# Bounding the number of indirect DMAs that GpSimd keeps in flight, in the token dispatch and in the gather of expert results

A Trainium2 kernel in raw Bass, reviewed for correctness before it was run.

## The reference

~~~python
import numpy as np
import jax
import jax.numpy as jnp
def _softmax(x, axis=-1):
    return jax.nn.softmax(x, axis=axis)
def _gelu(x):
    return jax.nn.gelu(x, approximate=True)
def _silu(x):
    return jax.nn.silu(x)
def _sigmoid(x):
    return jax.nn.sigmoid(x)
def _layernorm(x, axis=-1, eps=1e-05):
    m = jnp.mean(x, axis=axis, keepdims=True)
    v = jnp.var(x, axis=axis, keepdims=True)
    return (x - m) / jnp.sqrt(v + eps)
def _scatter_add(tgt, idx, src, axis=0):
    return tgt.at[idx].add(src)
def _segment_sum(src, seg, n):
    return jax.ops.segment_sum(src, seg, n)
kernel_name = 'mk_adj_ffn_d1_adj_r2_b0073f'
def setup_inputs(seed: int=0):
    np.random.seed(seed)
    _w = jnp.asarray
    def _rec_inputs():
        import jax
        import jax.numpy as jnp
        _gk = jax.random.key(seed)
        x = -0.0002928 + 1 * jax.random.normal(jax.random.fold_in(_gk, 1), (128, 128, 128), jnp.float32)
        _a = jax.random.bernoulli(jax.random.fold_in(_gk, 2), 0.0625, (128, 128, 128))
        _a = jnp.logical_or(_a, jnp.swapaxes(_a, -1, -2))
        _a = jnp.logical_or(_a, jnp.eye(128, dtype=bool))
        _af = _a.astype(jnp.float32)
        _af = _af * jax.random.uniform(jax.random.fold_in(_gk, 3), (128, 128, 128), jnp.float32, 0.05, 1)
        adj = _af
        return (x, adj)
    x, adj = _rec_inputs()
    def _L0_gnn_setup():
        import jax, jax.numpy as jnp
        import numpy as np
        B, N, D, H = (8, 1024, 128, 512)
        RMS_EPS = 1e-06
        def _rmsnorm(h, w, eps=RMS_EPS):
            var = jnp.mean(jnp.square(h), axis=-1, keepdims=True)
            return h * jax.lax.rsqrt(var + eps) * w
        key = jax.random.key(seed)
        ks = jax.random.split(key, 5)
        x = jax.random.normal(ks[0], (B, N, D), dtype=jnp.float32)
        adjacency = jax.random.uniform(ks[1], (B, N, N), dtype=jnp.float32)
        epsilon = jnp.zeros((), dtype=jnp.float32)
        W1 = jax.random.normal(ks[2], (D, H), dtype=jnp.float32) * (1.0 / np.sqrt(D))
        b1 = jnp.zeros((H,), dtype=jnp.float32)
        rms_weight = jnp.ones((H,), dtype=jnp.float32)
        W2 = jax.random.normal(ks[3], (H, D), dtype=jnp.float32) * (1.0 / np.sqrt(H))
        b2 = jnp.zeros((D,), dtype=jnp.float32)
        return {'x': x, 'adjacency': adjacency, 'epsilon': epsilon, 'W1': W1, 'b1': b1, 'rms_weight': rms_weight, 'W2': W2, 'b2': b2}
    _L0_gnn_all = _L0_gnn_setup()
    _L0_gnn_in = {k: v for k, v in _L0_gnn_all.items() if k in ('epsilon', 'W1', 'b1', 'rms_weight', 'W2', 'b2')}
    del _L0_gnn_all
    def _L0_ffn_setup():
        import jax, jax.numpy as jnp
        import numpy as np
        B, S, H, F, E, K = (8, 2048, 128, 256, 16, 2)
        EPS = 1e-05
        key = jax.random.key(seed)
        ks = jax.random.split(key, 9)
        sc = 0.02
        return {'x': jax.random.normal(ks[0], (B, S, H), dtype=jnp.float32), 'gate_w': jax.random.normal(ks[1], (H, E), dtype=jnp.float32) * sc, 'gate_b': jnp.zeros((E,), dtype=jnp.float32), 'w1': jax.random.normal(ks[2], (E, H, F), dtype=jnp.float32) * sc, 'b1': jnp.zeros((E, F), dtype=jnp.float32), 'w2': jax.random.normal(ks[3], (E, F, H), dtype=jnp.float32) * sc, 'b2': jnp.zeros((E, H), dtype=jnp.float32), 'gamma': jnp.ones((H,), dtype=jnp.float32), 'beta': jnp.zeros((H,), dtype=jnp.float32)}
    _L0_ffn_all = _L0_ffn_setup()
    _L0_ffn_in = {k: v for k, v in _L0_ffn_all.items() if k in ('gate_w', 'gate_b', 'w1', 'b1', 'w2', 'b2', 'gamma', 'beta')}
    del _L0_ffn_all
    return {'x': x, 'adj': adj, 'L0_gnn_epsilon': _L0_gnn_in['epsilon'], 'L0_gnn_W1': _L0_gnn_in['W1'], 'L0_gnn_b1': _L0_gnn_in['b1'], 'L0_gnn_rms_weight': _L0_gnn_in['rms_weight'], 'L0_gnn_W2': _L0_gnn_in['W2'], 'L0_gnn_b2': _L0_gnn_in['b2'], 'L0_ffn_gate_w': _L0_ffn_in['gate_w'], 'L0_ffn_gate_b': _L0_ffn_in['gate_b'], 'L0_ffn_w1': _L0_ffn_in['w1'], 'L0_ffn_b1': _L0_ffn_in['b1'], 'L0_ffn_w2': _L0_ffn_in['w2'], 'L0_ffn_b2': _L0_ffn_in['b2'], 'L0_ffn_gamma': _L0_ffn_in['gamma'], 'L0_ffn_beta': _L0_ffn_in['beta']}
def reference(x, adj, L0_gnn_epsilon, L0_gnn_W1, L0_gnn_b1, L0_gnn_rms_weight, L0_gnn_W2, L0_gnn_b2, L0_ffn_gate_w, L0_ffn_gate_b, L0_ffn_w1, L0_ffn_b1, L0_ffn_w2, L0_ffn_b2, L0_ffn_gamma, L0_ffn_beta):
    import jax
    import jax.numpy as jnp
    def _L0_gnn_ref(x, adjacency, epsilon, W1, b1, rms_weight, W2, b2):
        import jax, jax.numpy as jnp
        import numpy as np
        B, N, D, H = (8, 1024, 128, 512)
        RMS_EPS = 1e-06
        def _rmsnorm(h, w, eps=RMS_EPS):
            var = jnp.mean(jnp.square(h), axis=-1, keepdims=True)
            return h * jax.lax.rsqrt(var + eps) * w
        neighbor_sum = jnp.einsum('bnm,bmd->bnd', adjacency, x)
        agg = epsilon * x + neighbor_sum
        h = jnp.einsum('bnd,dh->bnh', agg, W1) + b1
        h = jax.nn.silu(_rmsnorm(h, rms_weight))
        out = jnp.einsum('bnh,hd->bnd', h, W2) + b2
        return out
    def _L0_ffn_ref(x, gate_w, gate_b, w1, b1, w2, b2, gamma, beta):
        import jax, jax.numpy as jnp
        import numpy as np
        B, S, H, F, E, K = (8, 2048, 128, 256, 16, 2)
        EPS = 1e-05
        gate_logits = x @ gate_w + gate_b
        topk_vals, topk_idx = jax.lax.top_k(gate_logits, K)
        topk_w = jax.nn.softmax(topk_vals, axis=-1)
        h = jax.nn.relu(jnp.einsum('bsh,ehf->bsef', x, w1) + b1)
        expert_out = jnp.einsum('bsef,efh->bseh', h, w2) + b2
        sel = jnp.take_along_axis(expert_out, topk_idx[:, :, :, None], axis=2)
        moe = jnp.sum(topk_w[..., None] * sel, axis=2)
        y = x + moe
        mu = jnp.mean(y, axis=-1, keepdims=True)
        var = jnp.var(y, axis=-1, keepdims=True)
        return (y - mu) / jnp.sqrt(var + EPS) * gamma + beta
    x = x + _L0_gnn_ref(_layernorm(x, axis=-1), adj, L0_gnn_epsilon, L0_gnn_W1, L0_gnn_b1, L0_gnn_rms_weight, L0_gnn_W2, L0_gnn_b2)
    x = x + _L0_ffn_ref(_layernorm(x, axis=-1), L0_ffn_gate_w, L0_ffn_gate_b, L0_ffn_w1, L0_ffn_b1, L0_ffn_w2, L0_ffn_b2, L0_ffn_gamma, L0_ffn_beta)
    return x
_drawn_inputs = setup_inputs
def setup_inputs(seed=0):
    import zlib
    import numpy as np
    out = dict(_drawn_inputs(seed))
    spreads = {'L0_gnn_b1': (0.0, 0.302),
     'L0_gnn_rms_weight': (1.0, 0.2),
     'L0_gnn_b2': (0.0, 0.1),
     'L0_ffn_gate_b': (0.0, 0.268),
     'L0_ffn_b1': (0.0, 0.8),
     'L0_ffn_b2': (0.0, 0.281),
     'L0_ffn_gamma': (1.0, 0.2),
     'L0_ffn_beta': (0.0, 0.1)}
    factors = {'L0_ffn_w1': 3.958, 'L0_ffn_w2': 3.116}
    for name, (base, spread) in spreads.items():
        noise = np.random.default_rng([zlib.crc32(name.encode()), seed]).standard_normal(out[name].shape)
        drawn = base * np.exp(spread * noise) if base else spread * noise
        out[name] = jnp.asarray(drawn.astype(out[name].dtype))
    for name, factor in factors.items():
        out[name] = (out[name] * factor).astype(out[name].dtype)
    return out
~~~

## The kernel before

This version passed the check below.

Parts that the change does not touch are left out, as marked.

~~~python
import concourse.bass as bass
from concourse import mybir
from contextlib import ExitStack
P = 128
NB = 128
GB = 4
NG = NB // GB
D = 128
H = 512
HC = H // P
E = 16
TOPK = 2
F = 256
FC = F // P
TOK = NB * P
ROW = D + 4
TILE = 256
TH = TILE // P
CAP = TOK + TILE
RING = 3
RING2 = 6
NT = TOK * TOPK // TILE + E - 1
CAP_T = CAP // TILE
FIRST = 15
EARLY = 2 * RING2
EARLY_AT = 22
EARLY_STEP = EARLY_AT + 3
FULL_AT = 29
SEGS = (2, 4, 6, 9, 12, 15, 18, 21, 25, FULL_AT)
NS = len(SEGS) + 2
LAG = 3
MIX_FROM = max(FIRST + 4 * min(c for c in SEGS if c > g) + E - 1 + LAG - 4 * g for g in range(FULL_AT))
MIXED = (NT - MIX_FROM) // GB
RINGM = 9
BLANK = 11
PG = 4
PLACES_AT = (EARLY, 44, 52, 64, 76, 88, 100)
ROOM_M = 6
NQ = NS * E
WROW = F + FC
LN_EPS = 1e-5
RMS_EPS = 1e-6
def gnn_moe(nc, x, adj_t, eps, w1, b1, rms_w, w2, b2, gate_w, gate_b, w_exp, w2_exp, b2_exp, gamma, beta, out):
    fp32, bf16, i32, u32 = mybir.dt.float32, mybir.dt.bfloat16, mybir.dt.int32, mybir.dt.uint32
    ALU, ACT, AX = mybir.AluOpType, mybir.ActivationFunctionType, mybir.AxisListType
    dispatched = nc.dram_tensor("dispatched", [(E + 1) * CAP, ROW], fp32, kind="Internal").ap()
    results = nc.dram_tensor("results", [NT * TILE, D], fp32, kind="Internal").ap()
    r_row = nc.dram_tensor("r_row", [RING, GB, P], fp32, kind="Internal").ap()
    b2_split = nc.dram_tensor("b2_split", [3, E * D], bf16, kind="Internal").ap()
    ctx = ExitStack()
    with ctx:
        def sb(name, shape, dt=fp32):
            return ctx.enter_context(nc.sbuf_tensor(name, shape, dt))
        def sem(name):
            return ctx.enter_context(nc.semaphore(name))
        def ring_of(name, n):
            return [sem(f"{name}{k}") for k in range(n)]
        ident = sb("ident", [P, P])
        eps_ident = sb("eps_ident", [P, P])
        ones_f = sb("ones_f", [P, 1])
        ones_b = sb("ones_b", [P, P], bf16)
        before = sb("before", [P, P], bf16)
        iota_e = sb("iota_e", [P, E], i32)
        base_i = sb("base_i", [P, E], i32)
        base_e = sb("base_e", [P, E])
        iota_ti = sb("iota_ti", [P, 2], i32)
        iota_t = sb("iota_t", [P, 2])
        eps_sb = sb("eps_sb", [P, 1])
        w1_sb = sb("w1_sb", [P, H])
        w2_sb = sb("w2_sb", [P, HC, D])
        b1_sb = sb("b1_sb", [P, HC])
        rms_sb = sb("rms_sb", [P, HC])
        b2_sb = sb("b2_sb", [P, D])
        b2e_sb = sb("b2e_sb", [E, D])
        b2e_part = sb("b2e_part", [E, 3, D], bf16)
        b2e = sb("b2e", [3, E * D], bf16)
        ln_eps = sb("ln_eps", [P, 1])
        ln_eps4 = sb("ln_eps4", [P, 1])
        rms_eps = sb("rms_eps", [P, 1])
        gram = sb("gram", [P, D])
        cross = sb("cross", [P, 1])
        b1_sq = sb("b1_sq", [P, HC])
        b1_sum = sb("b1_sum", [P, 1])
        b1_norm = sb("b1_norm", [P, 1])
        gw_sb = sb("gw_sb", [P, E])
        gw2_sb = sb("gw2_sb", [P, E])
        gb_sb = sb("gb_sb", [P, E])
        gamma_sb = sb("gamma_sb", [P, D])
        beta_sb = sb("beta_sb", [P, D])
        xs = sb("xs", [P, NB, D])
        adj_sb = sb("adj_sb", [P, RING, GB, P])
        bn = sb("bn", [P, 2, RING, GB, 3])
        msv = sb("msv", [P, RING, GB])
        sd = sb("sd", [P, 3, RING, GB])
        rs = sb("rs", [P, 3, RING, GB])
        nb = sb("nb", [P, 2, RING, GB])
        xn = sb("xn", [P, RING, GB, D])
        agg = sb("agg", [P, RING, GB * P])
        work = sb("work", [P, RING, HC, GB * P])
        prod = sb("prod", [P, GB * P])
        rms_r = sb("rms_r", [GB, RING, P])
        rms_b = sb("rms_b", [P, RING, GB * P])
        rows = sb("rows", [P, RING, GB, TOPK, ROW])
        ut = sb("ut", [P, GB * P])
        lgs = sb("lgs", [P, GB, E])
        top_v = sb("top_v", [P, GB, 8])
        top_i = sb("top_i", [P, GB, 8], u32)
        hot = sb("hot", [P, GB, TOPK, E])
        cnt = sb("cnt", [P, RING, GB, E], bf16)
        carry = sb("carry", [P, RING, GB, E], bf16)
        slot_e = sb("slot_e", [P, GB, E])
        slot_m = sb("slot_m", [P, GB, TOPK, E])
        slot_f = sb("slot_f", [P, GB * TOPK])
        slot_i = sb("slot_i", [P, RING, GB * TOPK], i32)
        slots = sb("slots", [P, NG, GB * TOPK])
        place = sb("place", [P, NG, GB * TOPK], i32)
        above_i = sb("above_i", [P, E], i32)
        above = sb("above", [P, E])
        closer = sb("closer", [P, E])
        nearer = sb("nearer", [P, PG * GB * TOPK])
        t_n = sb("t_n", [P, 2, 2, E])
        tot = sb("tot", [P, E])
        hist = sb("hist", [P, FULL_AT, GB, E], bf16)
        nt_i = sb("nt_i", [P, 2, NS, E], i32)
        nt_f = sb("nt_f", [P, NS - 1, E])
        upto_t = sb("upto_t", [P, NS + 1, E])
        run = sb("run", [P, 2, NS, E // 2 + E])
        b2e_rest = run[0:E].rearrange("p q s e -> p (q s e)")[:, 0:2 * D].rearrange("p (q d) -> p q d", q=2)
        sum_t = sb("sum_t", [P, NS])
        end_t = sb("end_t", [P, NS, E])
        jump = sb("jump", [P, 2, NS, E])
        cap_t = sb("cap_t", [P, NS, E])
        fill = sb("fill", [P, 2 * E])
        iota_ef = sb("iota_ef", [P, E])
        f_m = prod[0:1, 0:2 * EARLY * E].rearrange("p (q t e) -> p q t e", q=2, e=E)
        f_s = sb("f_s", [1, 2, EARLY])
        f_r = sb("f_r", [1, EARLY])
        first_table = sb("first_table", [1, EARLY, 2], i32)
        early_c = sb("early_c", [P, 2, E])
        nt_e = sb("nt_e", [P, 2, 2, E], i32)
        nt_ef = sb("nt_ef", [P, 2, E])
        away = sb("away", [P, E])
        need = sb("need", [1, NS - 1], i32)
        need_f = sb("need_f", [1, 1])
        done_w = sb("done_w", [1, LAG])
        run2 = sb("run2", [P, 2, 3 * E])
        pick = sb("pick", [P, 2 * E])
        room = work[:, :, :, :].rearrange("p a b c -> p (a b c)")
        t_m = adj_sb[:].rearrange("p k j n -> p (k j n)")[:, 0:4 * NQ].rearrange("p (a b q) -> p a b q", a=2, b=2)
        t_s = sb("t_s", [P, 2, 2])
        t_r = sb("t_r", [P, 2])
        t_c = sb("t_c", [P, 3, 2])
        table = sb("table", [1, NT + RING2, 3], i32)
        pad_row = sb("pad_row", [1, E], i32)
        pad = sb("pad", [P, TH, ROW])
        tin = sb("tin", [P, RING2, TH, ROW])
        wts = sb("wts", [P, RING2, WROW])
        w2_all = sb("w2_all", [P, FC, E * D])
        tut = sb("tut", [P, 2, TILE])
        hid = sb("hid", [P, 2, FC, TILE])
        w1t_sb = hid[:, 0].rearrange("p c n -> p (c n)").rearrange("p (c d) -> p c d", d=D)
        gate = sb("gate", [P, 2, TH])
        tout = sb("tout", [P, RING2, TH, D])
        tout_first = room[:, 0:RING2 * TILE].rearrange("p (k a d) -> p k a d", a=TH, d=D)
        more_room = rows[:].rearrange("p k b c w -> p (k b c w)")
        n3 = adj_sb
        blank = tout[:].rearrange("p k a d -> p (k a) d")[:, 0:BLANK]
        results_by_part = results.rearrange("(p a) d -> p a d", p=P)
        g3 = xn
        o3 = agg[:].rearrange("p k (j d) -> p k j d", d=D)
        bank = [ctx.enter_context(nc.psum_tensor(f"bank{k}", [P, 512], fp32)) for k in range(8)]
        h_ps, agg_ps, out_ps, q_ps, misc_ps = bank[0:4], bank[4], bank[5], bank[6], bank[7]
        tut_ps, hid_ps, exp_ps = bank[0:2], bank[2:4], bank[4:6]
        w1_in = sem("w1_in")
# ... lines 175 to 228 left out
        place_done = sem("place_done")
        scattered = ring_of("scattered", RING)
        tot_done = sem("tot_done")
        tab = sem("tab")
# ... lines 233 to 263 left out
        over_done = sem("over_done")
        moe_in = ring_of("moe_in", RINGM)
        p_sum = sem("p_sum")
        p_bn = sem("p_bn")
# ... lines 268 to 288 left out
        def moe_of(g):
            k = g % RINGM
            part, k = (room, k) if k < ROOM_M else (more_room, k - ROOM_M)
            n = GB * TOPK * D
            return part[:, k * n:(k + 1) * n].rearrange("p (j c d) -> p j c d", j=GB, c=TOPK)
        def tiles_and_groups(eng, tile_step, post_step, tail_step):
            pipeline(eng, tile_step, EARLY, EARLY + 1, (NG - 1) // RING2, MIX_FROM, RING2)
# ... lines 296 to 303 left out
        N_MADE = 6
# ... lines 305 to 309 left out
        def _(sp):
# ... lines 311 to 321 left out
                if has(i, g):
                    k = g % RING
                    if g >= RING:
                        sp.wait_ge(agg_done, count(i, g - RING + 1))
                    sp.dma_start(adj_sb[:, k], adj_t[:, bass.ds(count(i, g, GB), GB), :]).then_inc(adj_in[k], 16)
                g = t + 1
                if has(i, g):
                    k = g % RING
                    sp.wait_ge(rb_out, count(i, g + 1))
                    sp.dma_start(r_row[k], rms_r[:, k, :]).then_inc(r_moved[k], 16)
                    sp.wait_ge(r_moved[k], count(i, g // RING + 1, 16, 1))
                    sp.dma_start(rms_b[:, k], r_row[k].rearrange("j n -> (j n)").partition_broadcast(P))\
                        .then_inc(rb_in[k], 16)
                if i is None and t == -5:
                    sp.dma_start(w2_sb[:], w2).then_inc(mid_in, 16)
                if i is None and t == 0:
                    sp.wait_ge(made2, N_MADE2)
                if has(i, t, NT * TILE // P // BLANK):
                    sp.dma_start(results_by_part[:, bass.ds(count(i, t, BLANK), BLANK), :], blank).then_inc(zeroed, 16)
            pipeline(sp, step, *P1)
            sp.wait_ge(b2_cut, 1)
            sp.dma_start(b2_split.rearrange("k (e d) -> e k d", d=D), b2e_part[:]).then_inc(b2_moved, 16)
            sp.wait_ge(b2_moved, 16)
            sp.dma_start(b2e[:], b2_split).then_inc(b2_in, 16)
            sp.wait_ge(made2, N_MADE2)
            sp.dma_start(pad_rows(E * CAP), pad[:]).then_inc(padded, 16)
            def places_of(entries, at, hi, lo=0):
                _, got = nc.values_load_multi_w_load_instructions(
                    entries[0:1, bass.ds(at, 1), lo:hi].rearrange("p t q -> p (t q)"),
                    engines=[mybir.EngineType.SP], min_val=0, max_val=E * CAP,
                    skip_runtime_bounds_check_because="the table holds rows of the tile list alone")
                return got
            def tile_load(n, row, of_w):
                k = n % RING2
                r = nc.s_assert_within(row, 0, E * CAP, skip_runtime_bounds_check_because="clamped in the tile list")
                w = nc.s_assert_within(of_w, 0, (E - 1) * P,
                                       skip_runtime_bounds_check_because="clamped in the tile list")
                sp.dma_start(tin[:, k], dispatched[bass.ds(r, TILE), :].rearrange("(a p) w -> p a w", p=P))\
                    .then_inc(tin_in[k], 16)
                sp.dma_start(wts[:, k], w_exp[bass.ds(w, P), :]).then_inc(wts_in[k], 16)
            def tile_store(n, row, of_tile):
                d = nc.s_assert_within(row, 0, (NT - 1) * TILE,
                                       skip_runtime_bounds_check_because="tiles lie densely there")
                sp.dma_start(results[bass.ds(d, TILE), :].rearrange("(a p) d -> p a d", p=P), of_tile)\
                    .then_inc(t_kept[n % RING2], 16)
            def tile_step(i, t, ahead=None):
                n = t + 4
                loads, keeps = has(i, n, NT), has(i, n - RING2, NT)
                if loads or keeps:
                    got = places_of(table, count(i, n, 1, RING2), 3 if keeps else 2, 0 if loads else 2)
                    if keeps:
                        sp.wait_ge(t_out, count(i, n - RING2 + 1, 1, RING2))
                        tile_store(n, got[-1], tout[:, n % RING2])
                    if ahead is not None:
                        ahead()
                    if loads:
                        tile_load(n, got[0], got[1])
            sp.wait_ge(zeroed, NT * TILE // P // BLANK * 16)
            sp.wait_ge(first_done, 1)
            for k in range(RING):
                sp.wait_ge(scattered[k], 16 * GB * TOPK * len(range(k, EARLY_AT, RING)))
            for n in range(EARLY):
                if n >= RING2:
                    sp.wait_ge(t_out, n - RING2 + 1)
                tile_load(n, *places_of(first_table, n, 2))
            sp.wait_ge(pad_done, 1)
            _, starts = nc.values_load_multi_w_load_instructions(
                pad_row[0:1, 0:E // 2], engines=[mybir.EngineType.SP], min_val=0, max_val=E * CAP)
            for r in starts:
                sp.dma_start(pad_rows(r), pad[:]).then_inc(padded, 16)
            sp.wait_ge(table_done, 1)
            sp.wait_ge(kept_done, 1)
            def all_dispatched():
                sp.wait_ge(padded, 16 * (E + 1))
                for k in range(RING):
                    sp.wait_ge(scattered[k], 16 * GB * TOPK * len(range(k, NG, RING)))
            for n in range(EARLY, FIRST):
                tile_step(None, n - 4)
            for n in range(RING2):
                sp.wait_ge(t_out, n + 1)
                tile_store(n, places_of(table, n + RING2, 3, 2)[0], tout_first[:, n])
            tile_step(None, FIRST - 4, ahead=all_dispatched)
            def store(g):
                if 0 <= g < NG:
                    sp.wait_ge(p_o, g + 1)
                    sp.dma_start(out[:, g * GB:(g + 1) * GB, :], o3[:, g % RING]).then_inc(stored[g % RING], 16)
            lead = EARLY + 1
            turns = (MIX_FROM - lead) // RING2
            pipeline(sp, tile_step, FIRST - 3, lead, turns, MIX_FROM, RING2)
            for t in range(MIX_FROM, NT + RING2 - 4):
                tile_step(None, t)
                turn, quarter = divmod(t - MIX_FROM, GB)
                if quarter == 3 and turn < MIXED:
                    store(turn - 3)
            for g in range(MIXED - 3, NG):
                store(g)
            for k in range(RING):
                sp.wait_ge(stored[k], 16 * len(range(k, NG, RING)))
        @block.gpsimd
        def _(pool):
            nc.gpsimd.memset(ident[:], 0.0).then_inc(ini, 1)
            nc.gpsimd.memset(ln_eps[:], LN_EPS).then_inc(made, 1)
            nc.gpsimd.memset(ln_eps4[:], 4 * LN_EPS).then_inc(made, 1)
            nc.gpsimd.memset(rms_eps[:], RMS_EPS).then_inc(made, 1)
            nc.gpsimd.memset(ones_f[:], 1.0).then_inc(made, 1)
            pool.wait_ge(ini, 1)
            nc.gpsimd.affine_select(out=ident[:], in_=ident[:], compare_op=ALU.not_equal, fill=1.0, base=0,
                                    pattern=[[-1, P]], channel_multiplier=1).then_inc(made, 1)
            nc.gpsimd.memset(ones_b[:], 1.0).then_inc(made, 1)
            nc.gpsimd.memset(before[:], 1.0).then_inc(ini2, 1)
            nc.gpsimd.memset(rows[:], 0.0).then_inc(ini2, 1)
            nc.gpsimd.memset(pad[:], 0.0).then_inc(ini2, 1)
            nc.gpsimd.memset(carry[:, 0], 0.0).then_inc(made2, 1)
            nc.gpsimd.iota(iota_e[:], pattern=[[1, E]], base=0, channel_multiplier=0).then_inc(made2, 1)
            nc.gpsimd.iota(base_i[:], pattern=[[CAP, E]], base=0, channel_multiplier=0).then_inc(made2, 1)
            nc.gpsimd.iota(above_i[:], pattern=[[CAP, E]], base=CAP, channel_multiplier=0).then_inc(made2, 1)
            nc.gpsimd.memset(tout[:], 0.0).then_inc(made2, 1)
            nc.gpsimd.iota(iota_ti[:], pattern=[[P, 2]], base=0, channel_multiplier=1).then_inc(made2, 1)
            pool.wait_ge(ini2, 3)
            nc.gpsimd.affine_select(out=before[:], in_=before[:], compare_op=ALU.is_gt, fill=0.0, base=0,
                                    pattern=[[1, P]], channel_multiplier=-1).then_inc(made2, 1)
            for values, full, back in ((cap_t[:], CAP_T, (1 - E) * CAP_T), (jump[:, 1], 1, 1 - E)):
                nc.gpsimd.memset(values[:, :, 0:E - 1], float(full)).then_inc(made2, 1)
                nc.gpsimd.memset(values[:, 0:NS - 1, E - 1:E], float(back)).then_inc(made2, 1)
                nc.gpsimd.memset(values[:, NS - 1:NS, E - 1:E], float(full)).then_inc(made2, 1)
            nc.gpsimd.memset(hot[:], 0.0).then_inc(made2, 1)
            pool.wait_ge(made2, N_MADE2)
            def step(i, t):
                g = t - 3
                if has(i, g):
                    k = g % RING
                    pool.wait_ge(slot_done, count(i, g + 1))
                    pool.wait_ge(tanh_done, count(i, g + 1))
                    pool.nop(nofuse=True)
                    for n in range(GB * TOPK):
                        nc.gpsimd.indirect_dma_start(
                            dispatched, bass.IndirectOffsetOnAxis(slot_i[:, k, n:n + 1], 0),
                            rows[:, k, n // TOPK, n % TOPK, :], None).then_inc(scattered[k], 16)
            pipeline(pool, step, *P1)
            pool.wait_ge(x1_done, NG)
            pool.wait_ge(need_done, 2)
            _, needs = nc.values_load_multi_w_load_instructions(
                need[0:1, :], engines=[mybir.EngineType.Pool], min_val=FIRST, max_val=NT + LAG)
            for g in range(NG):
                if g == 0 or g in SEGS:
                    pool.wait_ge(t_out, needs[len([c for c in SEGS if c <= g])])
                if g % PG == 0:
                    pool.wait_ge(place_done, g // PG + 1)
                if g >= RINGM:
                    pool.wait_ge(p_n, g - RINGM + 1)
                pool.nop(nofuse=True)
                for n in range(GB * TOPK):
                    nc.gpsimd.indirect_dma_start(
                        moe_of(g)[:, n // TOPK, n % TOPK, :], None, results,
                        bass.IndirectOffsetOnAxis(place[:, g, n:n + 1], 0)).then_inc(moe_in[g % RINGM], 16)
        @block.tensor
        def _(pe):
            pe.wait_ge(w1_in, 32)
            pe.wait_ge(made, N_MADE)
            for c in range(HC):
                last = nc.tensor.transpose(h_ps[0][:, c * P:(c + 1) * P], w1_sb[:, c * P:(c + 1) * P], ident[:])
            last.then_inc(gram_tr, 1)
            pe.wait_ge(gram_ev, 3)
            for c in range(HC):
                nc.tensor.matmul(h_ps[1][:, 0:D], w1t_sb[:, c, :], w1t_sb[:, c, :],
                                 start=(c == 0), stop=(c == HC - 1))
            for c in range(HC):
                nc.tensor.matmul(h_ps[2][:, 0:1], w1t_sb[:, c, :], b1_sb[:, c:c + 1],
                                 start=(c == 0), stop=(c == HC - 1))
            nc.tensor.matmul(h_ps[3][:, 0:1], b1_sum[:, 0:1].broadcast_to([P, P]), ones_f[:],
                             start=True, stop=True).then_inc(gram_mm, 1)
            pe.wait_ge(gram_out, 3)
            def step(i, t):
                def hidden(c):
                    if t >= 1:
                        pe.wait_ge(z_done, count(i, HC * (t - 1) + c + 1, 1, RING * HC))
                    nc.tensor.matmul(h_ps[c][:, :], w1_sb[:, c * P:(c + 1) * P], agg[:, t % RING],
                                     start=True, stop=True).then_inc(h_done, 1)
                def out_layer(g, graphs):
                    for j in graphs:
                        for c in range(HC):
                            last = nc.tensor.matmul(out_ps[:, j * D:(j + 1) * D],
                                                    work[:, g % RING, c, j * P:(j + 1) * P], w2_sb[:, c, :],
                                                    start=(c == 0), stop=(c == HC - 1))
                    return last
                if has(i, t):
                    pe.wait_ge(agg_out, count(i, t + 1))
                    hidden(0)
                    hidden(1)
                g = t - 1
                if has(i, g):
                    if i is None and g == 0:
                        pe.wait_ge(mid_in, 16 * 4)
                    pe.wait_ge(s_done, count(i, HC * (g + 1), 1, RING * HC))
                    if g >= 1:
                        pe.wait_ge(x1_done, count(i, g))
                    out_layer(g, (0, 1))
                g = t - 3
                if has(i, g):
                    k = g % RING
                    if i is None and g == 0:
                        pe.wait_ge(made2, N_MADE2)
                    pe.wait_ge(cnt_done, count(i, g + 1))
                    if g >= 1:
                        pe.wait_ge(carry_done, count(i, g))
                    wide = lambda a, n: a.unsqueeze(1).broadcast_to([P, n, E])
                    nc.tensor.matmul(misc_ps[:, 0:GB * E], before[:],
                                     cnt[:, k].rearrange("p j e -> p (j e)"), start=True, stop=False)
                    for j in range(GB - 1):
                        nc.tensor.matmul(misc_ps[:, (j + 1) * E:GB * E].rearrange("p (j e) -> p j e", e=E),
                                         ones_b[:], wide(cnt[:, k, j, :], GB - 1 - j), start=False, stop=False)
                    for j in range(GB):
                        last = nc.tensor.matmul(misc_ps[:, 0:GB * E].rearrange("p (j e) -> p j e", e=E),
                                                ones_b[:], wide(carry[:, k, j, :], GB), start=False,
                                                stop=(j == GB - 1))
                    last.then_inc(rank_done, 1)
                g = t + 1
                if has(i, g):
                    k = g % RING
                    pe.wait_ge(rs_done[2], count(i, g + 1))
                    if has(i, g + 1):
                        pe.wait_ge(agg_out, count(i, g + 2))
                    nc.tensor.transpose(agg_ps[0:GB, 0:P], rs[:, 2, k, :], ident[:]).then_inc(rb_done, 1)
                g = t + 2
                if has(i, g):
                    pe.wait_ge(agg_out, count(i, g + 1))
                    if g >= 1:
                        pe.wait_ge(ms_out, count(i, g))
                    if i is None and t == EARLY_STEP + 1:
                        pe.wait_ge(early_out, 1)
                    nc.tensor.matmul(q_ps[:, :], gram[:], agg[:, g % RING], start=True, stop=True)\
                        .then_inc(q_done, 1)
                if has(i, t):
                    hidden(2)
                    hidden(3)
                g = t - 2
                if has(i, g):
                    k = g % RING
                    pe.wait_ge(u_done, count(i, g + 1))
                    if g >= 1:
                        pe.wait_ge(slote_done, count(i, g))
                    for j in range(GB):
                        last = nc.tensor.transpose(misc_ps[:, j * P:(j + 1) * P], rows[:, k, j, 0, 0:D],
                                                   ident[:])
                    last.then_inc(ut_done, 1)
                g = t - 1
                if has(i, g):
                    out_layer(g, (2, 3)).then_inc(out_done, 1)
                g = t + 3
                if has(i, g):
                    k = g % RING
                    pe.wait_ge(adj_done, count(i, g + 1))
                    pe.wait_ge(xn_done, count(i, g + 1))
                    if g >= 1:
                        pe.wait_ge(agg_out, count(i, g))
                    if has(i, g - 2):
                        pe.wait_ge(rb_out, count(i, g - 1))
                    for j in range(GB):
                        last = nc.tensor.matmul(agg_ps[:, j * P:(j + 1) * P], xn[:, k, j, :], adj_sb[:, k, j, :],
                                                start=True, stop=True)
                    last.then_inc(agg_done, 1)
                g = t + 2
                if has(i, g):
                    pe.wait_ge(prod_done, count(i, g + 1))
                    for j in range(GB):
                        last = nc.tensor.matmul(q_ps[:, j:j + 1], prod[:, j * P:(j + 1) * P], ones_f[:],
                                                start=True, stop=True)
                    last.then_inc(ms_done, 1)
                if i is None and t == EARLY_STEP:
                    pe.wait_ge(hist_done, EARLY_AT)
                    for q, upto in enumerate((SEGS[0], EARLY_AT)):
                        for j in range(GB):
                            last = nc.tensor.matmul(q_ps[:, (4 + q) * E:(5 + q) * E], ones_b[:], hist[:, upto - 1, j, :],
                                                    start=(j == 0), stop=(j == GB - 1))
                    last.then_inc(early_done, 1)
                g = t - 2
                if has(i, g):
                    if i is None and g == 0:
                        pe.wait_ge(gw2_made, 1)
                    pe.wait_ge(ut_out, count(i, g + 1))
                    for j in range(GB):
                        last = nc.tensor.matmul(misc_ps[:, j * E:(j + 1) * E], ut[:, j * P:(j + 1) * P],
                                                gw2_sb[:], start=True, stop=True)
                    last.then_inc(lg_done, 1)
                if i is None and t == NG - 1:
                    pe.wait_ge(hist_done, FULL_AT)
                    pe.wait_ge(ms_out, NG)
                    for j in range(GB):
# ... lines 610 to 613 left out
            def tile_step(i, t):
# ... lines 615 to 630 left out
                if has(i, n, NT):
# ... lines 632 to 636 left out
                    for c in range(FC):
                        last = nc.tensor.matmul(hid_ps[n % 2][:, c * TILE:(c + 1) * TILE],
                                                wts[:, k, c * P:(c + 1) * P], tut[:, n % 2, :],
                                                start=True, stop=True)
                    last.then_inc(t_h, 1)
                n = t - 1
                if has(i, n, NT):
# ... lines 644 to 647 left out
                    nc.tensor.matmul(exp_ps[n % 2][:, 0:TH * D].rearrange("p (a d) -> p a d", d=D), ones_b[0:3, :],
                                     b2e[0:3, bass.ds(e, D)].unsqueeze(1).broadcast_to([3, TH, D]),
                                     start=True, stop=False)
                    for a in range(TH):
                        for c in range(FC):
# ... lines 653 to 694 left out
        def _(act):
# ... lines 696 to 705 left out
            def step(i, t, ahead_of_ut=None):
# ... lines 707 to 730 left out
                if has(i, g):
# ... lines 732 to 734 left out
                    if g >= RING:
                        act.wait_ge(scattered[k], count(i, g // RING, 16 * GB * TOPK, 1))
                    act.wait_ge(nb_done[1], count(i, g + 1))
                    act.nop(nofuse=True)
                    for j in range(GB):
                        last = nc.scalar.activation(
                            rows[:, k, j, :, 0:D],
                            xs[:, bass.ds(count(i, g, GB) + j, 1), :].broadcast_to([P, TOPK, D]),
                            ACT.Identity, bias=nb[:, 1, k, j:j + 1], scale=rs[:, 1, k, j:j + 1])
                    last.then_inc(u_done, 1)
# ... lines 745 to 749 left out
                if has(i, g):
                    k = g % RING
                    act.wait_ge(nb_done[0], count(i, g + 1))
                    if g >= RING:
                        act.wait_ge(agg_done, count(i, g - RING + 1))
                    act.nop(nofuse=True)
                    for j in range(GB):
                        last = nc.scalar.activation(
# ... lines 758 to 808 left out
            def normalise(g, half):
                if 0 <= g < NG:
                    k = g % RING
                    if half == 0:
                        if g >= RING:
                            act.wait_ge(p_g, g - RING + 1)
                        act.wait_ge(p_nb, g + 1)
                        act.nop(nofuse=True)
                    for j in (2 * half, 2 * half + 1):
                        last = nc.scalar.activation(n3[:, k, j, :], moe_of(g)[:, j, 0, :], ACT.Identity,
# ... lines 819 to 840 left out
        def _(dve):
# ... lines 842 to 967 left out
            def step(i, t):
# ... lines 969 to 981 left out
                if has(i, g):
# ... lines 983 to 987 left out
                    dve.wait_ge(lg_out, count(i, g + 1))
                    dve.nop(nofuse=True)
                    for j in range(GB):
                        last = nc.vector.max(top_v[:, j, :], lgs[:, j, :])
                    last.then_inc(topv_done, 1)
                    dve.wait_ge(topv_done, count(i, g + 1))
                    dve.nop(nofuse=True)
                    for j in range(GB):
                        last = nc.vector.max_index(top_i[:, j, :], top_v[:, j, :], lgs[:, j, :])
# ... lines 997 to 1002 left out
                    nc.vector.tensor_tensor(
                        hot[:], iota_e[:, :].unsqueeze(1).unsqueeze(1).broadcast_to([P, GB, TOPK, E]),
                        top_i[:, :, 0:TOPK].unsqueeze(3).broadcast_to([P, GB, TOPK, E]), ALU.is_equal)\
                        .then_inc(hot_done, 1)
                    dve.wait_ge(hot_done, count(i, g + 1))
# ... lines 1008 to 1030 left out
                if has(i, g):
# ... lines 1032 to 1037 left out
                    nc.vector.tensor_tensor(slot_m[:], hot[:],
                                            slot_e[:].unsqueeze(2).broadcast_to([P, GB, TOPK, E]), ALU.mult)\
                        .then_inc(slotm_done, 1)
                    dve.wait_ge(slotm_done, count(i, g + 1))
# ... lines 1042 to 1074 left out
                if has(i, g):
                    dve.wait_ge(x_in[g % RING], count(i, g // RING + 1, 16, 1))
                    dve.nop(nofuse=True)
                    statistics(0, i, g)
                g = t - 1
                if has(i, g):
# ... lines 1081 to 1085 left out
                    dve.wait_ge(x1_done, count(i, g + 1))
                    dve.nop(nofuse=True)
                    statistics(1, i, g)
                g = t + 2
# ... lines 1090 to 1100 left out
            over = prod[:].rearrange("p (n e) -> p n e", e=E)
            of_entries = lambda a: a.unsqueeze(1).broadcast_to([P, PG * GB * TOPK, E])
            def places(i, c):
                groups = bass.ds(count(i, c, PG, 1), PG)
                own = slots[:, groups, :].rearrange("p g n -> p (g n)")
                link_p = count(i, 3 * c, 1, 3)
                nc.vector.tensor_tensor(over, own.unsqueeze(2).broadcast_to([P, PG * GB * TOPK, E]), of_entries(above[:]),
                                        ALU.is_ge).then_inc(over_done, 1)
                dve.wait_ge(over_done, link_p + 1)
# ... lines 1110 to 1228 left out
            def add_up(g):
                both = moe_of(g)
                dve.wait_ge(moe_in[g % RINGM], 16 * GB * TOPK * (g // RINGM + 1))
                nc.vector.tensor_tensor(both[:, :, 0, :], both[:, :, 0, :], both[:, :, 1, :], ALU.add)\
                    .then_inc(p_sum, 1)
            def moments(g):
                dve.wait_ge(p_sum, g + 1)
                dve.nop(nofuse=True)
                for q in range(GB // 2):
                    last = pair_statistics(0, g % RING, q, moe_of(g)[:, 2 * q:2 * (q + 1), 0, :])
# ... lines 1239 to 1275 left out
def kernel(**inputs):
# ... lines 1277 to 1297 left out
    args = [nc.dram_tensor(f"in_{k}", v.shape, mybir.dt.from_np(v.dtype), kind="ExternalInput").ap()
            for k, v in arrays.items()]
    out = nc.dram_tensor("out_0", (P, NB, D), mybir.dt.float32, kind="ExternalOutput").ap()
# ... lines 1301 to 1304 left out
~~~

## The change

The GpSimd queue issues eight indirect DMAs per group of four graphs, once to scatter token rows into `dispatched` and once to gather expert results into the `moe_of(g)` buffers. The change holds the queue to about `WINDOW = 2` such transfers at a time, so software descriptor generation does not run far ahead of the DMA engines. Before each further transfer, GpSimd waits on the group's own completion semaphore until the transfer two places earlier is counted. The gather also waits at the start of each group for most of the previous group's transfers.

~~~diff
--- before.py
+++ after.py
@@ -35,8 +35,9 @@
 BLANK = 11
 PG = 4
 PLACES_AT = (EARLY, 44, 52, 64, 76, 88, 100)
 ROOM_M = 6
+WINDOW = 2
 NQ = NS * E
 WROW = F + FC
 LN_EPS = 1e-5
 RMS_EPS = 1e-6
@@ -453,8 +454,12 @@
                     pool.wait_ge(slot_done, count(i, g + 1))
                     pool.wait_ge(tanh_done, count(i, g + 1))
                     pool.nop(nofuse=True)
                     for n in range(GB * TOPK):
+                        if n >= WINDOW:
+                            pool.wait_ge(scattered[k],
+                                         count(i, g // RING, 16 * GB * TOPK, 1) + 16 * (n - WINDOW + 1))
+                            pool.nop(nofuse=True)
                         nc.gpsimd.indirect_dma_start(
                             dispatched, bass.IndirectOffsetOnAxis(slot_i[:, k, n:n + 1], 0),
                             rows[:, k, n // TOPK, n % TOPK, :], None).then_inc(scattered[k], 16)
             pipeline(pool, step, *P1)
@@ -468,10 +473,16 @@
                 if g % PG == 0:
                     pool.wait_ge(place_done, g // PG + 1)
                 if g >= RINGM:
                     pool.wait_ge(p_n, g - RINGM + 1)
+                if g >= 1:
+                    pool.wait_ge(moe_in[(g - 1) % RINGM],
+                                 16 * (GB * TOPK * ((g - 1) // RINGM + 1) - WINDOW + 1))
                 pool.nop(nofuse=True)
                 for n in range(GB * TOPK):
+                    if n >= WINDOW:
+                        pool.wait_ge(moe_in[g % RINGM], 16 * (GB * TOPK * (g // RINGM) + n - WINDOW + 1))
+                        pool.nop(nofuse=True)
                     nc.gpsimd.indirect_dma_start(
                         moe_of(g)[:, n // TOPK, n % TOPK, :], None, results,
                         bass.IndirectOffsetOnAxis(place[:, g, n:n + 1], 0)).then_inc(moe_in[g % RINGM], 16)
         @block.tensor
~~~

## The check

The check is the build for the chip, then a run in the instruction-level simulator with its race detector on. The run must end, and the outputs must be finite and agree with the reference within bounds. The ways it can end:

A. it passes
B. a data race: two accesses to the same memory (SBUF, PSUM or DRAM) that nothing orders, a PSUM bank conflict among them
C. a semaphore race: a wait that different increments can meet, or an increment or clear that is not ordered with a wait and can change what the wait sees
D. deadlock or hang: instructions wait on each other for ever, whether the build finds the cycle, the simulator stops, or the run times out
E. NaN or inf turns up in an output or on the way
F. wrong values: finite, but they differ from the reference by more than the check allows
G. a read of memory that was never written or still holds another tile's data, or an access out of bounds
H. the build refuses the kernel: no space, an operand or instruction that the hardware rules do not allow, or a check of the builder such as low-precision accumulation
I. the chip stops the program with an error

## The review, before the run

**What the change touches.** Only the GpSimd stream changes. No address, tile, operand or increment differs. The new instructions are waits on `scattered[k]` and `moe_in[...]`, each followed by a nop, except that the wait at the head of a gather group shares the nop already there.

**Wait totals, scatter.** Group g adds 8 × 16 = 128 to `scattered[g % 3]`. Earlier groups of that slot left `128 * (g // RING)`, which is what `count(i, g // RING, 16 * GB * TOPK, 1)` gives. ScalarE uses the same expression before it rewrites `rows`. The added `16 * (n - WINDOW + 1)` is 16 at n=2 and 96 at n=7. By then n DMAs are issued and can supply 16n, so every threshold can be reached.

**Wait totals, gather.** The base `GB * TOPK * (g // RINGM)` is right for a ring of nine. The cross-group wait asks for 7 of the previous group's 8 transfers, all already issued. The window is slightly loose: n=0 and n=1 of a group can join one leftover, so three may be in flight. That is harmless.

**Deadlock.** Each new wait depends only on DMAs GpSimd has already issued, and these need nothing further from any engine. No cycle appears.

**Data hazards.** `rows[:, k]` is still rewritten only after ScalarE waits for full groups. `moe_of(g)` is still protected by `p_n`, and VectorE still waits for a whole group in `add_up`. Place indices and bounds are unchanged. Nothing here adds an uninitialised read or changes the numerics.

**Build.** `count(...)` plus a constant already occurs in `bass.ds(count(i, g, GB) + j, 1)`. Register-valued waits are common in these loops, so the new ones should lower.

**What a threshold proves.** Take group 0 at n=2. DMAs 0 and 1 have been issued back to back, both with `.then_inc(scattered[k], 16)`. GpSimd then waits for `scattered[0] >= 16`, while the two transfers can supply 32 between them. The intended reading is that DMA 0 is complete. Nothing orders DMA 1's increments after DMA 0's, so DMA 1 can satisfy the wait, or parts of both can.

The Trainium skill, "DMA: Bandwidth & Descriptors", says a transfer's 16 counts come from engines that finish independently. It warns that two DMAs in flight on one semaphore can satisfy a wait before the earlier one has landed. Issuing both from GpSimd does not remove this.

The same ambiguity repeats at every n from 2 to 7. At n=7 the wait is for 96 while up to 112 can arrive. The gather repeats it, and its cross-group wait asks for 112 of 128, so any one of the eight transfers could be the missing one if order is not assumed.

**Contrast with the old waits.** In the code shown, DMA semaphores are waited on at totals that cover every transfer that may be outstanding, leaving out those issued only after that total was itself seen to be reached. `scattered` advances by whole groups of 128, and the next group in a slot comes only after ScalarE has seen the previous total. `moe_in` is protected likewise through `p_n`. `padded` and `zeroed` are waited on at their final totals. The new waits break that pattern.

No data access relies on the new waits, so values should stay right. A detector that checks the waits themselves should still object, in the first scatter group. A pass would require it to treat DMAs of one queue as completing in order, or to ignore waits that guard no data.

The least trustworthy place is `pool.wait_ge(scattered[k], ... + 16 * (n - WINDOW + 1))`. One semaphore per in-flight position, or a wait for everything issued so far, would remove the ambiguity.

Chances: A 21%, B 2%, C 71%, D 2%, E 0.5%, F 0.5%, G 0.5%, H 2%, I 0.5%.

Forecast: C

## The result

The version failed with a semaphore race.

~~~text
SemaphoreRace: Pool (I-3205) waits for semaphore $170 scattered0 >= 16, which can be met by Pool (I-3200) (incremented it to 16) and also by Pool (I-3203) (incremented it to 32): on hardware the wait may pass after either.
~~~

## The repair

A later version passed the same check. Against the failing version:

~~~diff
--- before.py
+++ after.py
@@ -30,19 +30,19 @@
 NS = len(SEGS) + 2
 LAG = 3
 MIX_FROM = max(FIRST + 4 * min(c for c in SEGS if c > g) + E - 1 + LAG - 4 * g for g in range(FULL_AT))
 MIXED = (NT - MIX_FROM) // GB
 RINGM = 9
 BLANK = 11
 PG = 4
 PLACES_AT = (EARLY, 44, 52, 64, 76, 88, 100)
 ROOM_M = 6
-WINDOW = 2
+BURST = 4
 NQ = NS * E
 WROW = F + FC
 LN_EPS = 1e-5
 RMS_EPS = 1e-6
 def gnn_moe(nc, x, adj_t, eps, w1, b1, rms_w, w2, b2, gate_w, gate_b, w_exp, w2_exp, b2_exp, gamma, beta, out):
     fp32, bf16, i32, u32 = mybir.dt.float32, mybir.dt.bfloat16, mybir.dt.int32, mybir.dt.uint32
     ALU, ACT, AX = mybir.AluOpType, mybir.ActivationFunctionType, mybir.AxisListType
     dispatched = nc.dram_tensor("dispatched", [(E + 1) * CAP, ROW], fp32, kind="Internal").ap()
     results = nc.dram_tensor("results", [NT * TILE, D], fp32, kind="Internal").ap()
@@ -449,44 +449,42 @@
             pool.wait_ge(made2, N_MADE2)
             def step(i, t):
                 g = t - 3
                 if has(i, g):
                     k = g % RING
                     pool.wait_ge(slot_done, count(i, g + 1))
                     pool.wait_ge(tanh_done, count(i, g + 1))
                     pool.nop(nofuse=True)
                     for n in range(GB * TOPK):
-                        if n >= WINDOW:
-                            pool.wait_ge(scattered[k],
-                                         count(i, g // RING, 16 * GB * TOPK, 1) + 16 * (n - WINDOW + 1))
+                        if n and n % BURST == 0:
+                            pool.wait_ge(scattered[k], count(i, g // RING, 16 * GB * TOPK, 1) + 16 * n)
                             pool.nop(nofuse=True)
                         nc.gpsimd.indirect_dma_start(
                             dispatched, bass.IndirectOffsetOnAxis(slot_i[:, k, n:n + 1], 0),
                             rows[:, k, n // TOPK, n % TOPK, :], None).then_inc(scattered[k], 16)
             pipeline(pool, step, *P1)
             pool.wait_ge(x1_done, NG)
             pool.wait_ge(need_done, 2)
             _, needs = nc.values_load_multi_w_load_instructions(
                 need[0:1, :], engines=[mybir.EngineType.Pool], min_val=FIRST, max_val=NT + LAG)
             for g in range(NG):
                 if g == 0 or g in SEGS:
                     pool.wait_ge(t_out, needs[len([c for c in SEGS if c <= g])])
                 if g % PG == 0:
                     pool.wait_ge(place_done, g // PG + 1)
                 if g >= RINGM:
                     pool.wait_ge(p_n, g - RINGM + 1)
-                if g >= 1:
-                    pool.wait_ge(moe_in[(g - 1) % RINGM],
-                                 16 * (GB * TOPK * ((g - 1) // RINGM + 1) - WINDOW + 1))
+                if 1 <= g < MIXED:
+                    pool.wait_ge(moe_in[(g - 1) % RINGM], 16 * GB * TOPK * ((g - 1) // RINGM + 1))
                 pool.nop(nofuse=True)
                 for n in range(GB * TOPK):
-                    if n >= WINDOW:
-                        pool.wait_ge(moe_in[g % RINGM], 16 * (GB * TOPK * (g // RINGM) + n - WINDOW + 1))
+                    if g < MIXED and n and n % BURST == 0:
+                        pool.wait_ge(moe_in[g % RINGM], 16 * (GB * TOPK * (g // RINGM) + n))
                         pool.nop(nofuse=True)
                     nc.gpsimd.indirect_dma_start(
                         moe_of(g)[:, n // TOPK, n % TOPK, :], None, results,
                         bass.IndirectOffsetOnAxis(place[:, g, n:n + 1], 0)).then_inc(moe_in[g % RINGM], 16)
         @block.tensor
         def _(pe):
             pe.wait_ge(w1_in, 32)
             pe.wait_ge(made, N_MADE)
             for c in range(HC):
~~~

## Why

**Placing the message.** The tool names a wait for `scattered0 >= 16`. The threshold in the added scatter wait is `count(i, g // RING, 16 * GB * TOPK, 1) + 16 * (n - WINDOW + 1)`. On slot 0 it equals 16 only with `g // RING` = 0 and n = 2, so this is group 0, third transfer. I-3200 (to 16) and I-3203 (to 32) are therefore that group's transfers n=0 and n=1. Both carry `.then_inc(scattered[k], 16)`, and for n below `WINDOW` no wait stands between them.

**The fault.** When GpSimd reaches the wait, two transfers are outstanding on one semaphore, which can supply 32. The wait asks for 16 and is meant to say that transfer 0 is done. Transfer 1's counts can go towards that 16 too, and no wait orders the two completions.

The Trainium skill, "DMA: Bandwidth & Descriptors", says the engines of a transfer finish independently, each posting its own count. It advises one semaphore per in-flight slot. Parts of both transfers could therefore add up to 16.

The other new waits have the same shape. At n=7 the scatter asks for 96 above the base while 112 can arrive. The gather loop repeats this on `moe_in`, and its group-head wait asks for 112 of the 128 that the previous group adds. The run reported only the first scatter wait, so that the checker would object to the others is inferred.

**The repair.** Three of its lines remove the ambiguity.

- The scatter now waits at `n and n % BURST == 0`, which is n=4 alone, for the base plus `16 * n`. Four transfers have been issued by then and can supply exactly 64. The wait for 64 passes only when all four have landed.
- The gather's inner wait does the same with `16 * (GB * TOPK * (g // RINGM) + n)`.
- The group-head wait drops `- WINDOW + 1` and asks for `16 * GB * TOPK * ((g - 1) // RINGM + 1)`, everything issued so far on that semaphore.

This is a cure. Each wait now equals the whole sum issued on its semaphore at that point, so it proves what it appears to prove. The price is a change of scheme: a rolling window becomes a drain after the first four transfers of a group, and in the gather another drain before the next group, there for groups below `MIXED` alone. The scatter starts its next group without draining the last four.

**What does not matter to the race.** The value 4 does not. A burst of 2 with full-total waits would be equally unambiguous (not run), and so would a rolling window with a separate semaphore per in-flight position (not run). By the same counting the bound `MIXED` does not matter either (not run without it). `MIX_FROM` works out to 49 and `NT` to 143, so `MIXED` is 23, and the gather issues groups 23 to 31 without the new waits.

**Not settled.** The evidence does not show whether bounding the queue helps speed. It also does not show whether the failing version had any fault beyond this kind, since the message names one wait.

## On a chip

In the code shown the wait would probably only fail to bound the queue as meant: by the skill page "DMA: Bandwidth & Descriptors" it can pass while transfer 0 is still in flight. No wrong data should follow, because the consumers shown (ScalarE before it rewrites `rows`, SP before its first tile loads and in `all_dispatched`, VectorE in `add_up`) wait for full group totals, and the version without the new waits passed the check. That conclusion rests on the code and the earlier pass; no chip run is shown.

## The review in hindsight

The review was right in the letter, the line and the trip. What decided it was asking what `scattered[0] >= 16` proves with two transfers issued, after the arithmetic had shown every threshold reachable. The comparison of 16 wanted against 32 available is what the tool reported.

One side remark is flawed: "so three may be in flight". It counts a single leftover transfer from the previous group. The group-head wait looks only at `moe_in[(g - 1) % RINGM]` and asks for 112 of 128. Without completion order, a transfer from group g-2 could still be outstanding too, since GpSimd's later window waits do not ask for it until its slot comes round again. The bound of three thus assumed the very ordering that the review went on to deny. It did not affect the forecast.

## What to carry to other kernels

For every wait on a DMA semaphore, compare the threshold with the sum of all increments that can have been issued on it by then, from any engine, leaving out those issued only after that threshold was itself seen to be reached. If the sum is larger, the wait does not say which transfer finished, even when all come from one queue. Look for this when a change adds throttling or a rolling window: either wait for everything that can have been issued by then, or give each in-flight slot its own semaphore, and make the comparison again for each wait. The check can fail on such a wait even where no data appears to depend on it.
